# A change to a kernel

A Trainium2 kernel in raw Bass. Each change is traced through the code before it is run; then its result is given, and at the end why.

## The inputs

From the reference program:

~~~python
kernel_name = 'mk_sandwich_d1_jaxref_r4_b9a437'
~~~

The reference program's inputs, by name, type and shape:

~~~text
L0_attn_x: float32 [16, 512, 256]
L0_attn_w_q: float32 [256, 1024]
L0_attn_w_k: float32 [256, 1024]
L0_attn_w_v: float32 [256, 2048]
L0_attn_w_a: float32 [256, 16]
L0_attn_w_b: float32 [256, 16]
L0_attn_w_g: float32 [256, 2048]
L0_attn_w_out: float32 [2048, 256]
L0_attn_A_log: float32 [16]
L0_attn_dt_bias: float32 [16]
L0_attn_conv_q: float32 [1024, 4]
L0_attn_conv_k: float32 [1024, 4]
L0_attn_conv_v: float32 [2048, 4]
L0_attn_norm_w: float32 [128]
L0_ffn_Wv: float32 [256, 256]
L0_ffn_bv: float32 [256]
L0_ffn_Wg: float32 [8, 256]
L0_ffn_bg: float32 [8]
L0_ffn_Wp: float32 [8, 8, 256]
L0_ffn_alpha: float32 []
L0_ffn_g_r: float32 [8]
L0_ffn_b_r: float32 [8]
L0_ffn_g_c: float32 [8]
L0_ffn_b_c: float32 [8]
L0_ffn_W1: float32 [8, 32, 256]
L0_ffn_b1: float32 [8, 32]
L0_ffn_W2: float32 [8, 256, 32]
L0_ffn_b2: float32 [8, 256]
~~~

## The kernel

This version passes the check below. Parts that the changes do not touch are left out, as marked.

~~~python
from contextlib import ExitStack
import concourse.bass as bass
from concourse import mybir
ALU = mybir.AluOpType
ACT = mybir.ActivationFunctionType
AX = mybir.AxisListType
F32 = mybir.dt.float32
F16 = mybir.dt.float16
U32 = mybir.dt.uint32
P = 128
D = 256
KT = D // P
NB, T = 16, 512
H, DK, DV = 16, 64, 128
NP = H // 2
NIT = NP * NB
CH = T // P
NU = 2 * CH
# ... lines 19 to 21 left out
NTILE = NB * CH
E, INNER, PP = 8, 32, 8
COMPUTE = (mybir.EngineType.PE, mybir.EngineType.Activation, mybir.EngineType.DVE, mybir.EngineType.Pool)
EVERY = COMPUTE + (mybir.EngineType.SP,)
NEG = -1.0e30
LN_EPS = 1e-5
N_QKV = 2 * P + 2 * P
SLOT_ORDER = """
    a_silu1.1 c_acc0.3 c_sq1.3 c_KS2.3 c_m1.3 b_Ue01.2 b_Me40.2 b_V40.2 b_M11.2 c_R2.3 b_Me11.2 b_U40.2 b_kT.1 c_p1.3
# ... lines 31 to 37 stand in the diff
    d_rows.1 c_yTe2.3 y_xT.1 y_xf0.0 b_U31.2 b_bm51.2 a_silu2.1 b_M41.2 b_Me41.2 b_Tf0.1 a_tap31.1 b_Ue31.2 b_g0.1
    b_M00.1 c_u3.3 a_tap32.1 b_tg0.1 b_U41.2 b_V41.2 c_O3.3 b_Ue41.2 a_tap33.1 c_out2.3 b_Me00.1 b_Ve41.2 b_U00.1
    b_sg0.1 b_M51.2 b_lo0.1 b_V00.1 a_tanh3.1 b_qT.1 a_silu3.1 c_Z0.2 c_acc2.3 c_sq3.3 b_bm10.1 b_Ve00.1 x_bn0.4
    b_bm20.1 b_Me51.2 b_lo1.2 b_V51.2 b_kk1.1 b_Ve51.2 b_root.1 c_m3.3 c_p3.3 b_M10.1 b_Ue00.1 c_u0.2 b_sq1.1 b_U51.2
    b_Me10.1 b_P1.2 c_y3.3 c_yT3.3 b_bm30.1 x_x0.5 x_x1.5 b_ev10.1 c_SU0.2 b_n1.1 b_ev11.1 b_Ue51.2 c_yTe3.3 y_xf1.0
# ... lines 43 to 49 stand in the diff
""".split()
EXPERT_ORDER = """
    l_x o_sh1.6 t_idx.5 o_n1.6 t_gap.5 t_idxf.5 t_e2.5
    t_hot.5 t_den.5 t_sh0.5 q_cn.4 w_V1.5 h_th1.4 t_sh1.5 t_w.5 t_we.5 x_bn1.1 h_s0.4 w_turn.5 x_xT.3 w_T.5 h_z1.4
    r_sum.4 h_mm0.3 x_mv1.1 r_mean.4 w_b0.5 w_mm.5 o_sum.6 r_cen.4 r_cen2.4 w_b1.5 w_hw0.5 w_hw1.5 r_var.4 q_mm.3
    x_xf.2 w_out0.5 x_ve1.1 r_vare.4 r_rstd.4 q_b.3 q_sq.3 h_s1.4 w_out1.5 x_rs1.1 q_c2.3 o_bn0.5 r_n0.4 o_mv0.5
    r_n1.4 h_th0.3 o_ve0.5 r_score.4 h_z0.3 o_rs0.5 o_bn1.5 x_turn.2 h_mm1.3 r_bias.4 o_mv1.5 o_sh0.5 o_ve1.5
    o_store.6 o_rs1.5 x_sh1.1 x_sh0.2 x_y1.2 x_x1.3 x_bn0.0 x_mv0.1 x_ve0.1 x_rs0.1 t_max.4 o_n0.5 w_V0.4
""".split()
LATE_FROM = 2
def lags_of(order):
    return {step.split(".")[0]: int((step + ".0").split(".")[1]) for step in order}
# ... lines 62 to 75 left out
class Steps:
    def __init__(self, nc, ctx):
        self.nc, self.ctx, self.at, self.last, self.done_ahead = nc, ctx, {}, {}, set()
    def series(self, name, steps):
        sem = self.ctx.semaphore(name)
        self.last[name] = len(steps) - 1
        for k, step in enumerate(steps):
            self.at[step] = (sem, name, k, len(steps))
    def find(self, name):
        if name not in self.at:
            self.series(name, [name])
# ... lines 87 to 89 left out
    def done(self, instruction, name):
        sem, series, k, n = self.find(name)
        assert k == (self.last[series] + 1) % n, (name, self.last[series])
        self.last[series] = k
        instruction.then_inc(sem, 1)
    def loaded(self, dma, name):
        dma.then_inc(self.sem(name), 16)
    def need(self, eng, i, *names):
        if isinstance(i, int) and i < 0:
            return
        latest = {}
        for name in names:
            sem, series, k, n = self.find(name)
            if series not in latest or latest[series][1] < k:
                latest[series] = (sem, k, n, i - 1 if name in self.done_ahead else i)
        for sem, k, n, item in latest.values():
            if not isinstance(item, int) or item >= 0:
                eng.wait_ge(sem, item * n + (k + 1))
# ... lines 108 to 115 left out
class Chain:
    def __init__(self, nc, ctx, name, per):
        self.sem, self.per, self.k = ctx.semaphore(name), per, 0
# ... lines 119 to 166 left out
        for before in self.turn[name]:
# ... lines 168 to 173 left out
def make_constants(nc, ctx, sb):
# ... lines 175 to 177 left out
    def step(ins):
        ins.then_inc(s_const, 1)
        n[0] += 1
        pool.wait_ge(s_const, n[0])
    c = {}
    c["ident"] = sb("ident", [P, P], F32)
    c["ident16"] = sb("ident16", [P, P], F16)
    c["upper"] = sb("upper", [P, P], F32)
    for name in ("half", "minus_half"):
        c[name] = sb(name, [P, 16], F32)
    c["mask"] = sb("mask", [P, NLEV, P], F16)
# ... lines 189 to 195 stand in the diff
        v = view_of.rearrange("p (b t r) -> p b t r", t=2, r=size)[:, :, 1, :]
        step(pool.memset(v, value))
        yield
        step(pool.affine_select(out=v, in_=v, pattern=[[-2 * size, nblk], [0, size]], compare_op=ALU.is_ge,
                                fill=0.0, base=0, channel_multiplier=1))
        yield
        step(pool.affine_select(out=v, in_=v, pattern=[[2 * size, nblk], [0, size]], compare_op=ALU.is_ge,
                                fill=0.0, base=size - 1, channel_multiplier=-1))
        yield
    def build_later():
        yield
        step(pool.tensor_copy(c["ident16"][:], c["ident"][:]))
        yield
        step(pool.memset(c["upper"][:], 1.0))
        yield
        step(pool.affine_select(out=c["upper"][:], in_=c["upper"][:], pattern=[[1, P]], compare_op=ALU.is_ge,
                                fill=0.0, base=0, channel_multiplier=-1))
        yield
        step(pool.memset(c["mask"][:], 0.0))
# ... lines 215 to 217 left out
        step(pool.memset(c["first"][:], 0.0))
        yield
        yield from block_mask(c["first"][:], 1, -1.0)
        step(pool.tensor_tensor(c["first"][:], c["first"][:], c["ident16"][:], ALU.add))
        yield
        for lev in range(NLEV):
            step(pool.memset(c["bm"][:, lev], 0.0))
            yield
            step(pool.memset(c["m1"][:, lev, 0, :], 0.0))
            odd = lambda t: t.rearrange("p u (b k r) -> p u b k r", k=2, r=2 << lev)[:, :, :, 1, :]
# ... lines 228 to 236 stand in the diff
                            fill=0.0, base=0, channel_multiplier=1))
    step(pool.memset(c["still"][:], 0.0))
    for name, value in (("half", 0.5), ("minus_half", -0.5)):
        step(pool.memset(c[name][:], value))
    later = build_later()
    next(later)
    return c, s_const, n[0], later
NORM_ORDER = """
# ... lines 245 to 274 left out
def phase_norm(nc, c, later, x, w_ab, xT_dram, gate_tok, g_dram, w_dram, normw, a_log, dt_bias, acc, a, next_s,
               next_tiles, late):
    with Phase(nc) as ctx:
        sb = lambda name, shape, dt=F32: ctx.enter_context(nc.sbuf_tensor(name, shape, dt))
        pe, act, dve, pool, sp = nc.tensor, nc.scalar, nc.vector, nc.gpsimd, nc.sync
# ... lines 280 to 292 left out
        s.series("n_dve", ["n_bn", "n_mv", "n_ve"])
        s.series("g_act", ["g_abs", "g_exp", "g_th"])
# ... lines 295 to 299 left out
        def loads_later(t):
# ... lines 301 to 312 left out
            if t == 2:
                sp.dma_start(alog, a_log.partition_broadcast(P)).then_inc(s_small, 16)
                for j in range(4):
                    sp.dma_start(dtb[j * H:(j + 1) * H, :], dt_bias.unsqueeze(1)).then_inc(s_small, 16)
# ... lines 317 to 321 left out
        def tile(i):
# ... lines 323 to 348 left out
            if (yield "n_sh"):
# ... lines 350 to 352 left out
                s.done(dve.scalar_tensor_tensor(shift[p][:], mv[:, :, 0], -1.0, rstd[p][:], ALU.mult, ALU.mult), "n_sh")
# ... lines 354 to 360 left out
            if (yield "n_xq"):
# ... lines 362 to 364 left out
                s.done(pool.tensor_scalar(xn[p][:, k, :], x_in[q][:, k, :], rstd[p][:, k:k + 1], shift[p][:, k:k + 1],
                                          ALU.mult, ALU.add), "n_xq")
# ... lines 367 to 404 left out
        def decay(g):
# ... lines 406 to 410 left out
            tok = lambda n: gate_tok[n].rearrange("p (q x) -> p q x", q=NP)[:, :, 4 * g * NU:4 * (g + 1) * NU].rearrange(
# ... lines 412 to 445 left out
            if (yield "g_spt"):
# ... lines 447 to 451 left out
                for j in range(4):
                    ins = dve.tensor_tensor(by_chunk[:, :, j, :], of_batch(j),
                                            alog.unsqueeze(1).broadcast_to([P, CH, H]), ALU.mult)
# ... lines 455 to 499 left out
ATTN_LAST = NIT - NB
EARLY = 14
# ... lines 502 to 511 left out
EPS_Q = 4 * DK * DV * LN_EPS
def phase_delta(nc, c, a, normw, xT_dram, g_dram, gate_tok, acc, ctx, s, tiles, late, landing, s_raw, w_dram):
    with ctx:
        sb = lambda name, shape, dt=F32: ctx.enter_context(nc.sbuf_tensor(name, shape, dt))
        two = lambda name, shape, dt=F32: [sb(f"{name}{p}", shape, dt) for p in range(2)]
        bank = lambda name: ctx.enter_context(nc.psum_tensor(name, [P, 512], F32))
        pe, act, dve, pool, sp = nc.tensor, nc.scalar, nc.vector, nc.gpsimd, nc.sync
        REST = CH - 1
# ... lines 520 to 524 left out
        kq = two("kq", [P, 2, T])
        vch = sb("vch", [P, 2, T])
        cv = two("cv", [P, T])
        grow = sb("grow", [P, NU, P])
        gam = sb("gam", [P, REST, P])
        dec = sb("dec", [P, NU, P])
        sq = sb("sq", [P, T])
        ss = sb("ss", [P, 2, NU])
        rc = sb("rc", [P, NU])
        nk, kend = sb("nk", [P, NU]), sb("kend", [P, NU])
        bat = sb("bat", [P, 3, NU, P])
        bt = bat[:, 1]
# ... lines 537 to 544 stand in the diff
        root = two("root", [P, NU])
        epsq = two("epsq", [P, NU])
# ... lines 547 to 553 stand in the diff
        yT = sb("yT", [P, 2, P])
        sqo = sb("sqo", [P, 2, DV], F16)
        msq, rms = sb("msq", [P, NU]), sb("rms", [P, NU])
        x_stats, x_mv = sb("x_stats", [P, CH, 6]), sb("x_mv", [P, CH, 2])
        x_rstd, x_shift = sb("x_rstd", [P, CH]), sb("x_shift", [P, CH])
        y_stats, y_mv = sb("y_stats", [P, CH, 6]), sb("y_mv", [P, CH, 2])
        y_rstd, y_shift = sb("y_rstd", [P, CH]), sb("y_shift", [P, CH])
        x_in = [gate_tok[k][:, n * D:(n + 1) * D] for k in range(2) for n in range(3)]
        ps_a = [bank("ps_a0"), bank("ps_a1")]
        ps_b = bank("ps_b")
        halves = (bank("b0"), bank("b1"))
        bu, cs, co = late
        banks = Banks(s, [
            [(f"a_proj{j}", f"a_silu{j}") for j in (0, 2)] + [(f"b_kk{g}", f"b_ev{g}0") for g in range(2)]
            + [(f"c_out{m}", f"c_acc{m}") for m in (0, 2)],
            [(f"a_proj{j}", f"a_silu{j}") for j in (1, 3)] + [(f"b_kk{g}", f"b_ev{g}1") for g in range(2)]
            + [(f"c_out{m}", f"c_acc{m}") for m in (1, 3)],
            [("b_kT", "b_ktok"), ("b_qT", "b_n1")] + [(f"b_g{n}", f"b_sg{n}") for n in range(2)]
            + [(f"b_vT{h}", f"b_vtok{h}") for h in range(2)],
            [("b_Tq0", "b_T0")], [("b_Tq1", "b_T1")],
            [(f"b_U{l}{g}", f"b_Ue{l}{g}") for l in range(NLEV) for g in range(2)],
            [(f"c_KS{m}", f"c_R{m}") for m in range(1, CH)] + [(f"c_Z{m}", f"c_u{m}") for m in range(CH)]
            + [(f"c_SU{m}", f"c_S{m}") for m in range(CH - 1)],
            [(f"c_O{m}", f"c_yTe{m}") for m in range(CH)],
        ], LAG, NIT)
        free = banks.free
        for g in range(2):
            for name in ("b_M", "b_Me", "b_V", "b_Ve", "b_U", "b_Ue", "b_bm"):
                s.series(f"{name}.{g}", [f"{name}{l}{g}" for l in range(NLEV)])
        for j in range(4):
# ... lines 584 to 589 stand in the diff
        for name in ("x_y", "x_x"):
            s.series(name, [f"{name}{m}" for m in range(CH)])
        for name in ("c_SU", "c_S"):
            s.series(name, [f"{name}{m}" for m in range(CH - 1)])
        for name in ("c_Z", "c_u", "c_O", "c_sq", "c_m", "c_p", "c_y", "c_yT", "c_yTe", "c_out", "c_acc"):
            s.series(name, [f"{name}{m}" for m in range(CH)])
        def load_x(i, b, par):
            s.need(sp, i - 2, "a_proj0", "a_proj1", "a_proj2", "a_proj3", "b_g0", "b_g1")
            s.loaded(sp.dma_start(xin[par][:], xT_dram[bass.ds(b, 1)].rearrange("a p k t -> p (a k) t")),
                     f"xin_in{par}")
        def load_grow(hp, b):
            i = hp * NB + b
            row = lambda h: g_dram[bass.ds(b * H + hp * 2 + h, 1), :]
            s.need(sp, i - 1, "b_sel")
            units = grow[:].rearrange("p (k h) t -> p h k t", h=2)
            for h in range(2):
                s.loaded(sp.dma_start(units[:, h], row(h).rearrange("a (k t) -> (a k) t", t=P).partition_broadcast(P)),
                         f"grow_in{h}")
# ... lines 608 to 614 stand in the diff
                         f"gam_in{h}")
        def load_rows(hp, b):
            load_grow(hp, b)
            load_gam(hp, b)
        def load_pair(hp):
            i = hp * NB
            pair = w_qkv[bass.ds(hp, 1)].rearrange("a p n -> p (a n)")
            of_tile = lambda j: (wqkv[:, :, j * P:(j + 1) * P],
# ... lines 623 to 627 left out
            s.need(sp, i - 1, "a_tap03", "a_tap13", "a_tap23", "a_tap33")
# ... lines 629 to 641 left out
            if isinstance(hp, int):
# ... lines 643 to 647 left out
                for b in range(NB - 4, EARLY):
# ... lines 649 to 654 left out
        def load_residual(b):
            s.need(sp, ATTN_LAST - 1, "b_w1", "b_E0", "b_E1")
# ... lines 657 to 662 left out
        s.series("d_act", ["d_abs", "d_exp", "d_th", "d_ln", "d_rows"])
        s.series("d_dve", ["d_max", "d_add", "d_spt", "d_beta", "d_cums"])
        s.series("d_pe", ["d_turn", "d_cum", "d_rmm"])
# ... lines 666 to 668 left out
        def last_decay():
            g, HALF = NB // 4 - 1, P // 2
            z, gt, gr = bu, cs, co
# ... lines 672 to 675 left out
            tok = lambda n: gate_tok[n][:, 0:NIT * NU].rearrange("p (q x) -> p q x", q=NP)[:, :, 4 * g * NU:4 * (g + 1) * NU].rearrange(
# ... lines 677 to 690 left out
            if (yield "d_add"):
                s.need(dve, 0, "d_ln", "d_max")
                s.done(dve.tensor_tensor(at(soft, 0), at(soft, 0), at(grown, 0), ALU.add), "d_add")
            if (yield "d_turn"):
                s.need(pe, 0, "d_add", "d_th")
# ... lines 696 to 698 left out
                s.done(ins, "d_turn")
            if (yield "d_spt"):
                s.need(dve, 0, "d_turn")
                of_batch = lambda j: gt[:, 4 * j * H:4 * (j + 1) * H].rearrange("p (k r) -> p k r", k=CH)
                for j in range(4):
                    ins = dve.tensor_tensor(by_chunk[:, :, j, :], of_batch(j),
                                            alog.unsqueeze(1).broadcast_to([P, CH, H]), ALU.mult)
                s.done(ins, "d_spt")
            if (yield "d_beta"):
                s.need(dve, 0, "d_turn")
                s.done(dve.tensor_scalar(tok(1), by_pair(gt[:, 16 * H:32 * H]), 1.0, None, ALU.add), "d_beta")
            if (yield "d_cum"):
                s.need(pe, 0, "d_spt", "d_beta")
# ... lines 712 to 727 left out
        def compose():
            wv, wvn, w1e, bvb, wr, bvc, alpha, ew, made = raw_weights(acc)
            first, cross = halves[0], (halves[1], halves[0])
            tall = co[:, 400:480]
            if (yield "k_turn"):
# ... lines 733 to 739 left out
                pool.tensor_copy(bvb, bvc.unsqueeze(2).broadcast_to([P, KT, P])).then_inc(s_wq, 1)
            if (yield "k_cp"):
                dve.wait_ge(s_wp, 1)
                dve.tensor_copy(wvn, first[:].rearrange("p (m n) -> p m n", m=KT)).then_inc(s_wd, 1)
            if (yield "k_prod"):
# ... lines 745 to 769 left out
            if (yield "k_mix"):
# ... lines 771 to 775 left out
                pool.tensor_scalar(ew["b1h"], ew["b1c"], 0.5, None, ALU.mult).then_inc(s_wq, 1)
                pool.tensor_scalar(alpha, alpha, 1.0, 0.5, ALU.add, ALU.mult).then_inc(s_wq, 1)
                pool.tensor_tensor(ew["rowb"][:, 0:E], ew["rowb"][:, 0:E], part[:, 0, :], ALU.add).then_inc(s_wq, 1)
                pool.wait_ge(s_wq, 3)
                pool.tensor_scalar(part[:, 2, :], part[:, 2, :], alpha, None, ALU.mult).then_inc(s_wq, 1)
                pool.tensor_scalar(part[:, 4, :], part[:, 4, :], alpha, None, ALU.mult).then_inc(s_wq, 1)
# ... lines 782 to 785 left out
        def residual(i):
            b = i - ATTN_LAST
# ... lines 788 to 804 left out
            if (yield "x_rs"):
                s.need(pool, b, "x_ve")
                s.done(pool.tensor_tensor(x_rstd[:], x_rstd[:], c["minus_half"][:, 0:CH], ALU.pow), "x_rs")
            if (yield "x_sh"):
                s.need(dve, b, "x_rs")
                s.done(dve.scalar_tensor_tensor(x_shift[:], x_mv[:, :, 0], -1.0, x_rstd[:], ALU.mult, ALU.mult), "x_sh")
# ... lines 811 to 815 left out
        def first_experts():
# ... lines 817 to 825 left out
            if (yield "y_mv"):
                s.need(dve, 0, "y_bn1")
                settle(dve, still[:, 12:14])
                for m in range(CH):
                    ins = dve.bn_aggr(y_mv[:, m, :], y_stats[:, m, :])
                s.done(ins, "y_mv")
            if (yield "y_ve"):
                s.need(dve, 0, "y_mv")
                s.done(dve.tensor_scalar(y_rstd[:], y_mv[:, :, 1], LN_EPS, None, ALU.add), "y_ve")
            if (yield "y_rs"):
                s.need(pool, 0, "y_ve")
                s.done(pool.tensor_tensor(y_rstd[:], y_rstd[:], c["minus_half"][:, 0:CH], ALU.pow), "y_rs")
            if (yield "y_sh"):
                s.need(dve, 0, "y_rs")
                s.done(dve.scalar_tensor_tensor(y_shift[:], y_mv[:, :, 0], -1.0, y_rstd[:], ALU.mult, ALU.mult), "y_sh")
# ... lines 841 to 848 left out
            if (yield "y_turn"):
                s.need(pe, 0, "y_xf1")
                s.need(pe, last, "b_vtok0", "b_vtok1", "b_sg0", "b_sg1", "b_ktok", "b_n1", "b_T0")
# ... lines 852 to 860 left out
        def residual_add(i):
            b = i - ATTN_LAST
# ... lines 863 to 869 left out
        def stage_a(i, p):
            dest = [kq[p][:, p, :], kq[p][:, 1 - p, :], vch[:, 0, :], vch[:, 1, :]]
            hp = i // NB
            def project(j):
# ... lines 874 to 887 left out
                for r in range(1, TAPS):
                    if (yield f"a_tap{j}{r}"):
                        s.need(dve, i, f"a_tap{j}{r - 1}" if r > 1 else f"a_cv{j}")
                        if r == 1:
                            s.need_dma(dve, hp, "tap_in")
                        s.done(dve.scalar_tensor_tensor(y[:, r:], ps[:, 0:T - r], tap[:, j, TAPS - 1 - r:TAPS - r], y[:, r:],
                                                        ALU.mult, ALU.add), f"a_tap{j}{r}")
                if (yield f"a_tanh{j}"):
                    s.need(act, i, f"a_tap{j}{TAPS - 1}")
                    s.done(act.activation(ps[:], y[:], ACT.Tanh, scale=0.5), f"a_tanh{j}")
# ... lines 898 to 904 stand in the diff
            return [project(j) for j in range(4)]
        def stage_b(i, p):
            tok = lambda k: gate_tok[k][:, bass.ds(i * NU, NU)]
            col = lambda t, u: t[:, u:u + 1]
            units = lambda g: slice(4 * g, 4 * g + 4)
            in_units = lambda t: t[:].rearrange("p (u t) -> p u t", t=P)
            at = bat[:, 2 * p]
            def keys():
                if (yield "b_kT"):
                    s.need(pe, i, "a_silu1")
                    free(pe, i, "b_kT")
                    for m in range(CH):
                        ins = pe.transpose(ps_b[:, m * P:(m + 1) * P], kq[p][:, 1 - p, m * P:(m + 1) * P], c["ident"][:])
                    s.done(ins, "b_kT")
# ... lines 919 to 924 stand in the diff
                    s.need(dve, i - 1, "b_ss")
                    s.done(dve.tensor_reduce(ss[:, 0], sq[:].rearrange("p (u e) -> p u e", e=DK), AX.X, ALU.add), "b_n0")
                if (yield "b_ss"):
                    s.need(dve, i, "b_n0")
                    s.need(dve, i - 1, "b_root", "b_rc")
                    s.done(dve.tensor_scalar(nk[:], ss[:, 0], 4e-6, None, ALU.add), "b_ss")
                if (yield "b_rc"):
                    s.need(dve, i, "b_ss")
                    s.need(dve, i - 1, "b_w1")
                    s.done(dve.reciprocal(rc[:], nk[:]), "b_rc")
                if (yield "b_w1"):
                    s.need(dve, i, "b_rc")
                    s.need(dve, i - 2, "b_ev00", "b_ev01", "b_ev10", "b_ev11", "b_kw")
                    s.done(dve.tensor_tensor(w1[p][:], rc[:], tok(1), ALU.mult), "b_w1")
                if (yield "b_kw"):
                    s.need(pool, i, "b_w1", "b_E0", "b_E1")
                    s.need(pool, i - 1, "b_ktok")
                    s.done(pool.tensor_tensor(kend[:], w1[p][:], dec[:, :, P - 1], ALU.mult), "b_kw")
                if (yield "b_ktok"):
# ... lines 944 to 950 stand in the diff
            def roots():
                if (yield "b_root"):
                    s.need(pool, i, "b_ss")
                    s.need(pool, i - 2, "b_vtok0", "b_vtok1")
                    s.done(pool.tensor_tensor(root[p][:], nk[:], c["half"][:, 0:NU], ALU.pow), "b_root")
            def queries():
                if (yield "b_qT"):
                    s.need(pe, i, "a_silu0")
                    free(pe, i, "b_qT")
                    for m in range(CH):
                        ins = pe.transpose(ps_b[:, m * P:(m + 1) * P], kq[p][:, p, m * P:(m + 1) * P], c["ident"][:])
                    s.done(ins, "b_qT")
                if (yield "b_sq1"):
                    s.need(act, i, "b_qT")
                    s.done(act.activation(ps_b[:], ps_b[:], ACT.Square), "b_sq1")
                if (yield "b_n1"):
                    s.need(dve, i, "b_sq1")
                    s.need(dve, i - 1, "b_eps")
                    s.done(dve.tensor_reduce(ss[:, 1], ps_b[:].rearrange("p (u e) -> p u e", e=DK), AX.X, ALU.add), "b_n1")
# ... lines 970 to 973 left out
            def decays():
                if (yield "b_sel"):
                    s.need_dma(pool, i, "grow_in0")
                    s.need_dma(pool, i, "grow_in1")
                    s.need(pool, i - 1, "b_ev00", "b_ev01", "b_ev10", "b_ev11", "b_kw")
                    settle(pool, still[:, 0:2])
                    s.done(pool.affine_select(out=dec[:], in_=grow[:], pattern=[[0, NU], [1, P]], compare_op=ALU.is_ge,
                                              fill=NEG, base=0, channel_multiplier=-1), "b_sel")
                for g in range(2):
                    if (yield f"b_E{g}"):
                        s.need(act, i, "b_sel")
                        for u in range(4 * g, 4 * g + 4):
                            ins = act.activation(dec[:, u, :], dec[:, u, :], ACT.Exp,
                                                 bias=gate_tok[0][:, bass.ds(i * NU + u, 1)])
                        s.done(ins, f"b_E{g}")
            def decayed_kq():
                if (yield "b_gam"):
                    s.need_dma(act, i, "gam_in0")
                    s.need_dma(act, i, "gam_in1")
                    s.done(act.activation(gam[:], gam[:], ACT.Exp), "b_gam")
                if (yield "b_gend"):
# ... lines 995 to 1005 stand in the diff
                    s.need_dma_of(pe, i, "xin_in", p)
                    s.need_dma(pe, i // NB, "wg_in")
                    for m in range(2):
                        t = slice((2 * n + m) * P, (2 * n + m + 1) * P)
                        for k in range(KT):
                            ins = pe.matmul(ps_b[:, m * 2 * DV:(m + 1) * 2 * DV], xin[p][:, k, t], wg[:, k, :],
                                            start=k == 0, stop=k == KT - 1)
                    s.done(ins, f"b_g{n}")
# ... lines 1014 to 1018 left out
                if (yield f"b_sg{n}"):
                    s.need(dve, i, f"b_tg{n}")
                    s.done(dve.scalar_tensor_tensor(both, both, 1.0, ps_b[:], ALU.add, ALU.mult), f"b_sg{n}")
            def turn_v(h):
# ... lines 1023 to 1028 left out
                if (yield f"b_vtok{h}"):
                    s.need(dve, i, f"b_vT{h}", "b_root")
                    s.need(dve, i - 2, f"c_R{CH - 1}", "c_Z0")
                    scale = root[p][:].rearrange("p (c h) -> p c h", h=2)[:, :, h:h + 1].broadcast_to([P, CH, DV])
                    s.done(dve.tensor_tensor(vtok[p][:].rearrange("p (c h) e -> p c h e", h=2)[:, :, h, :],
                                             ps_b[:].rearrange("p (c e) -> p c e", e=DV), scale, ALU.mult), f"b_vtok{h}")
            def products(g):
                if (yield f"b_kk{g}"):
                    s.need(pe, i, "a_silu0", "a_silu1")
                    free(pe, i, f"b_kk{g}")
                    for n in range(2):
                        t = slice((2 * g + n) * P, (2 * g + n + 1) * P)
                        for k in range(2):
                            rows = slice(k * DK, (k + 1) * DK)
                            ins = pe.matmul(ps_a[k][:, n * 2 * P:(n + 1) * 2 * P], kq[p][rows, 1 - p, t],
                                            kq[p][rows, :, t], start=True, stop=True)
                            if n:
                                s.done(ins, f"b_kk{g}{k}")
            def scaled(g, k):
                ps = ps_a[k]
                if (yield f"b_ev{g}{k}"):
                    s.need(dve, i, f"b_kk{g}{k}", f"b_E{g}", "b_w1")
                    s.need(dve, i - 1, f"b_bm{NLEV - 1}{g}", f"b_lo{g}")
                    s.need(dve, i - 2, f"c_O{2 * g + 1}")
                    for n in range(2):
                        u = 4 * g + 2 * n + k
                        ins = dve.scalar_tensor_tensor(bat[:, p:p + 2, u, :],
                                                       ps[:, n * 2 * P:(n + 1) * 2 * P]
                                                       .rearrange("p (q t) -> p q t", q=2), col(w1[p], u),
                                                       dec[:, u, :].unsqueeze(1).broadcast_to([P, 2, P]),
                                                       ALU.mult, ALU.mult)
                    s.done(ins, f"b_ev{g}{k}")
            def masks(g):
                if (yield f"b_diag{g}"):
                    s.need(pool, i, f"b_ev{g}0", f"b_ev{g}1")
# ... lines 1064 to 1067 left out
                if (yield f"b_t2{g}"):
                    s.need(pool, i, f"b_diag{g}")
                    s.need(pool, i - 1, f"b_F{g}")
                    s.done(pool.tensor_tensor(tt[:, 1, units(g), :], bt[:, units(g), :],
                                              c["first"][:].unsqueeze(1).broadcast_to([P, 4, P]), ALU.mult), f"b_t2{g}")
                for l in range(NLEV):
                    if (yield f"b_bm{l}{g}"):
                        s.need(pool, i - 1, f"b_M{l}{g}")
                        s.done(pool.tensor_tensor(half_of(bm[:, l, units(g), :], l, 1), half_of(bt[:, units(g), :], l, 1),
                                                  half_of(c["mask"][:, l, :].unsqueeze(1).broadcast_to([P, 4, P]), l, 1),
                                                  ALU.mult), f"b_bm{l}{g}")
# ... lines 1079 to 1092 left out
            def invert(g):
                bank = halves[g]
                if (yield f"b_Tq{g}"):
                    s.need(pe, i, f"b_t2{g}")
                    free(pe, i, f"b_Tq{g}")
                    for k in range(4):
                        ins = pe.transpose(bank[:].bitcast(F16)[:, k * P:(k + 1) * P], tt[:, 1, 4 * g + k, :],
                                           c["ident16"][:])
                    s.done(ins, f"b_Tq{g}")
                if (yield f"b_Tf{g}"):
                    s.need(act, i, f"b_Tq{g}")
                    s.done(act.copy(tt[:, 0, units(g), :],
                                    bank[:].bitcast(F16)[:, 0:4 * P].rearrange("p (u t) -> p u t", t=P)), f"b_Tf{g}")
# ... lines 1106 to 1135 left out
                if (yield f"b_R{g}"):
                    s.need(dve, i, f"b_P{g}")
                    s.done(dve.tensor_tensor(r16[:, units(g), :], c["ident"][:].unsqueeze(1).broadcast_to([P, 4, P]),
                                             in_units(bank), ALU.subtract), f"b_R{g}")
                if (yield f"b_F{g}"):
                    s.need(pe, i, f"b_R{g}", f"b_Ue{NLEV - 1}{g}")
                    for k in range(4):
                        u = 4 * g + k
                        pe.matmul(bank[:, k * P:(k + 1) * P], r16[:, u, :], tt[:, 1, u, :], start=True, stop=False)
# ... lines 1145 to 1165 left out
            for g in range(2):
                threads += [gate(g), turn_v(g), products(g), scaled(g, 0), scaled(g, 1), masks(g), parts(g), invert(g),
                            grow_other(g)]
            return threads
        def stage_c(i, p):
            at = bat[:, 2 * p]
            k_in, q_in = 1 - p, p
            def recur():
# ... lines 1174 to 1183 stand in the diff
                            s.done(dve.tensor_tensor(rr[:], vtok[p][:, 2 * m:2 * m + 2, :],
                                                     cs[:, 0:2 * DV].rearrange("p (h e) -> p h e", h=2), ALU.subtract),
                                   f"c_R{m}")
                    if (yield f"c_Z{m}"):
                        if m == 0:
                            s.need(pe, i, "b_T0", "b_vtok0", "b_vtok1")
                        else:
                            s.need(pe, i, f"c_R{m}", f"b_T{m // 2}")
                        free(pe, i, f"c_Z{m}")
                        for h in range(2):
                            rhs = rr[:, h, :] if m else vtok[p][:, h, :]
                            ins = pe.matmul(cs[:, (2 + h) * DV:(3 + h) * DV], tinv[p][:, 2 * m + h, :], rhs, start=True,
                                            stop=True)
                        s.done(ins, f"c_Z{m}")
                    if (yield f"c_u{m}"):
                        s.need(act, i, f"c_Z{m}")
                        if m:
                            s.need(act, i, f"c_O{m - 1}")
                        else:
                            s.need(act, i - 1, f"c_O{CH - 1}")
                        s.done(act.copy(uu[:], cs[:, 2 * DV:4 * DV].rearrange("p (h e) -> p h e", h=2)), f"c_u{m}")
                    if m < CH - 1:
                        if (yield f"c_SU{m}"):
# ... lines 1207 to 1225 stand in the diff
                        if (yield f"c_S{m}"):
                            s.need(dve, i, f"c_SU{m}")
                            if m:
# ... lines 1229 to 1235 stand in the diff
                                ins = dve.scalar_tensor_tensor(state[:], state[:], gend[p][:, m - 1:m], new, ALU.mult,
                                                               ALU.add)
                            s.done(ins, f"c_S{m}")
            def emit(m):
                out, turned = co[:, 0:2 * DV], co[:, 2 * DV:4 * DV]
                col = lambda t, h: t[:, 2 * m + h:2 * m + h + 1]
                both = slice(2 * m, 2 * m + 2)
                if (yield f"c_sq{m}"):
                    s.need(act, i, f"c_O{m}")
                    s.need(act, i - 1, f"c_m{m}")
                    for h in range(2):
                        ins = act.activation(sqo[:, h, :], out[:, h * DV:(h + 1) * DV], ACT.Square, accum_out=col(msq, h))
# ... lines 1248 to 1255 left out
                if (yield f"c_y{m}"):
# ... lines 1257 to 1261 left out
                    for h in range(2):
                        e = slice(h * DV, (h + 1) * DV)
                        ins = dve.scalar_tensor_tensor(yy[:, h, :], out[:, e], col(rms, h), sg[p][:, m, e], ALU.mult,
                                                       ALU.mult)
# ... lines 1266 to 1278 left out
                if (yield f"c_out{m}"):
                    s.need(pe, i, f"c_yTe{m}")
                    s.need(pe, i // NB, "c_ws")
# ... lines 1282 to 1293 left out
            def scale():
                if (yield "c_ws"):
                    s.need_dma(pool, i // NB, "wo_in")
                    s.done(pool.tensor_scalar(wo[:], wo[:], normw[:, 0:1], 0.5 * DV ** 0.5, ALU.mult, ALU.mult), "c_ws")
            return [recur()] + [emit(m) for m in range(CH)] + ([scale()] if i % NB == 0 else [])
        def body(t, par):
# ... lines 1300 to 1304 left out
            if isinstance(t, int):
                for lag in (4, 5):
                    if ATTN_LAST <= t - lag < ATTN_LAST + EARLY:
# ... lines 1308 to 1313 left out
        def load_first():
# ... lines 1315 to 1323 left out
            sp.wait_ge(s_wq, 7)
            sp.wait_ge(s_wd, n_wd)
            sp.dma_start(w_dram, raw_weights(acc)[-1]).then_inc(s_made, 16)
            load_rows(0, 2)
            load_x(3, 3, 1)
            load_rows(0, 3)
            sp.wait_ge(s_last, 16)
            sp.wait_ge(s_made, 16)
            with sp.Fori(4, NB, 2) as b:
# ... lines 1333 to 1338 stand in the diff
        load_pair(NP - 1)
        s_early = ctx.semaphore("e_made_in")
        s.need(sp, NIT - 1, "a_proj0", "a_proj1", "a_proj2", "a_proj3")
        sp.dma_start(wq[:, 0:N_EW], w_dram).then_inc(s_early, 16)
        sp.wait_ge(s_early, 16)
        in_slots(NIT, LAGS, body)
        ctx.sems += [sem for sem, _ in landing]
        ctx.finish()
def build(nc, a, out):
    with ExitStack() as ctx:
        sb = lambda name, shape, dt=F32: ctx.enter_context(nc.sbuf_tensor(name, shape, dt))
# ... lines 1350 to 1358 left out
        with ExitStack() as gates:
            gate = lambda name, width: gates.enter_context(nc.sbuf_tensor(name, [P, width], F32))
            gate_tok = [gate(f"gate_tok{k}", NIT * NU + NU) for k in range(2)]
# ... lines 1362 to 1365 left out
            late = [gates.enter_context(nc.psum_tensor(n, [P, 512], F32)) for n in ("bu", "cs", "co")]
            landing, s_raw = phase_norm(nc, c, later, a["x"], a["w_ab"], xT_dram, [g[:, 0:NIT * NU] for g in gate_tok], g_dram, w_dram,
# ... lines 1368 to 1370 left out
def phase_experts(nc, c, a, made, xT, acc, out):
    with Phase(nc) as ctx:
        sb = lambda name, shape, dt=F32: ctx.enter_context(nc.sbuf_tensor(name, shape, dt))
        two = lambda name, shape, dt=F32: [sb(f"{name}{p}", shape, dt) for p in range(2)]
        bank = lambda name: ctx.enter_context(nc.psum_tensor(name, [P, 512], F32))
        pe, act, dve, pool, sp = nc.tensor, nc.scalar, nc.vector, nc.gpsimd, nc.sync
# ... lines 1377 to 1388 left out
        x_in = two("e_x", [P, CH, D])
# ... lines 1390 to 1392 left out
        rv, pv = two("e_rv", [P, CH, 2, E]), sb("e_pv", [P, CH, E * PP])
# ... lines 1394 to 1398 left out
        top, idx = sb("e_top", [P, CH, 8]), sb("e_idx", [P, CH, 8], U32)
# ... lines 1400 to 1405 left out
        hz, hth, hw = sb("e_hz", [P, KT, T]), sb("e_hth", [P, KT, T]), two("e_hw", [P, KT, T])
        yo = two("e_yo", [P, CH, D])
# ... lines 1408 to 1418 left out
        for k in range(2):
            s.series(f"x_dve{k}", [f"x_bn{k}", f"x_mv{k}", f"x_ve{k}", f"x_sh{k}"])
        for k in range(2):
            s.series(f"o_dve{k}", [f"o_bn{k}", f"o_mv{k}", f"o_ve{k}", f"o_sh{k}"])
        s.series("r_dve", ["r_sum", "r_mean", "r_cen", "r_cen2", "r_var", "r_vare", "r_n0", "r_n1", "r_score", "r_bias"])
        s.series("t_dve", ["t_max", "t_idx", "t_gap", "t_idxf", "t_hot", "t_den", "t_sh0", "t_sh1", "t_w", "t_we"])
        for name in ("h_mm", "h_th", "h_z", "h_s", "w_hw", "w_V", "w_b", "w_out"):
            s.series(name, [f"{name}{k}" for k in range(2)])
# ... lines 1427 to 1451 left out
        def load(i, p):
            if (yield "l_x"):
                s.need(sp, i - EARLY - 2, "x_x1")
# ... lines 1455 to 1457 left out
        def spreads(i, n, k, chunks, sums, mvk, vek, rsk, shk, reader):
# ... lines 1459 to 1473 left out
            if (yield shk):
                s.need(dve, n, rsk)
                s.done(dve.scalar_tensor_tensor(shift[:, k, chunks], mv[:, k, chunks, 0], -1.0, rstd[:, k, chunks], ALU.mult,
                                                ALU.mult),
                       shk)
        def late_residual(i, p):
            n = i - EARLY
# ... lines 1481 to 1486 left out
            yield from spreads(i, n, 0, slice(0, CH), ["x_bn0"], "x_mv0", "x_ve0", "x_rs0", "x_sh0", "x_y1")
# ... lines 1488 to 1496 left out
        def norm_x(i, p):
            tiles = acc[:, bass.ds(i * CH, CH), :]
            if (yield "x_bn1"):
                s.need(dve, i - 1, "x_mv1")
                s.need(dve, i - EARLY, "x_x1")
# ... lines 1502 to 1504 left out
            yield from spreads(i, i, 1, slice(0, CH), ["x_bn1"], "x_mv1", "x_ve1", "x_rs1", "x_sh1", "x_xf")
# ... lines 1506 to 1524 left out
        def router_products(i, p):
# ... lines 1526 to 1533 left out
            if (yield "q_b"):
# ... lines 1535 to 1538 left out
                bias = rowb[:].unsqueeze(1).broadcast_to([P, CH, NR])
# ... lines 1540 to 1549 left out
            if (yield "q_cn"):
                s.need(pool, i, "q_c2")
                s.need(pool, i - 2, "r_score")
                s.done(pool.tensor_tensor(rv[p][:, :, 1, :], c2[:],
                                          c["half"][:].unsqueeze(1)[:, :, 0:E].broadcast_to([P, CH, E]), ALU.pow),
                       "q_cn")
        def hidden(i, p, m):
# ... lines 1557 to 1571 left out
            if (yield f"h_s{m}"):
                s.need(dve, i, f"h_z{m}", f"h_th{m}")
                s.need(dve, i - 2, "w_out1")
                s.done(dve.scalar_tensor_tensor(hw[p][:, m, :], hth[:, m, :], 1.0, hz[:, m, :], ALU.add, ALU.mult),
                       f"h_s{m}")
        def route(i, p):
            flat = rv[p][:].rearrange("p c k e -> p (c k) e")
            along = lambda t: t[:].unsqueeze(2).broadcast_to([P, 2 * CH, E])
# ... lines 1580 to 1584 left out
            if (yield "r_mean"):
                s.need(dve, i, "r_sum")
                s.done(dve.tensor_scalar(total[:], total[:], 1.0 / E, None, ALU.mult), "r_mean")
# ... lines 1588 to 1590 left out
            if (yield "r_cen2"):
                s.need(dve, i, "r_cen")
                s.done(dve.tensor_tensor(cen2[:], flat, flat, ALU.mult), "r_cen2")
# ... lines 1594 to 1596 left out
            if (yield "r_vare"):
                s.need(dve, i, "r_var")
                s.done(dve.tensor_scalar(var[:], var[:], 1.0 / E, LN_EPS, ALU.mult, ALU.add), "r_vare")
# ... lines 1600 to 1603 left out
            if (yield "r_n0"):
                s.need(dve, i, "r_rstd")
                s.done(dve.tensor_tensor(flat, flat, along(var), ALU.mult), "r_n0")
            if (yield "r_n1"):
                s.need(dve, i, "r_n0")
                s.done(dve.tensor_tensor(pairs, pairs, gains.unsqueeze(1).broadcast_to([P, CH, 2 * E]), ALU.mult),
# ... lines 1610 to 1613 left out
            if (yield "r_bias"):
                s.need(dve, i, "r_score")
                s.done(dve.tensor_tensor(score[:], score[:], rows[:, 3, :].unsqueeze(1).broadcast_to([P, CH, E]), ALU.add),
# ... lines 1617 to 1642 left out
            if (yield "t_hot"):
                s.need(dve, i, "t_idxf")
                for k in range(2):
                    ins = dve.tensor_tensor(hot[:, k], expert[:], idxf[:, :, k:k + 1].broadcast_to([P, CH, E]),
# ... lines 1647 to 1654 left out
            if (yield "t_sh1"):
                s.need(dve, i, "t_sh0")
                s.done(dve.tensor_tensor(share[:, :, 1], share[:, :, 0], e2[:], ALU.mult), "t_sh1")
            if (yield "t_w"):
                s.need(dve, i, "t_hot", "t_sh1")
                for k in range(2):
                    ins = dve.tensor_tensor(hot[:, k], hot[:, k], share[:, :, k:k + 1].broadcast_to([P, CH, E]), ALU.mult)
                s.done(ins, "t_w")
            if (yield "t_we"):
                s.need(dve, i, "t_w")
                s.need(dve, i - 1, "w_turn")
                both = lambda k: hot[:, k].unsqueeze(2).broadcast_to([P, CH, 2, E])
# ... lines 1667 to 1686 left out
            for m in range(KT):
                if (yield f"w_hw{m}"):
                    s.need(dve, i, "w_mm", f"h_s{m}")
                    s.done(dve.tensor_tensor(hw[p][:, m, :], hw[p][:, m, :], wb[m][:], ALU.mult), f"w_hw{m}")
        def values(i, p, half):
            o = [ob[2 * half + k][:, 0:D] for k in range(2)]
            tok = [slice((2 * half + k) * P, (2 * half + k + 1) * P) for k in range(2)]
# ... lines 1694 to 1725 left out
        def finish(i, p, half):
            yield from spreads(i, i, 2, slice(2 * half, 2 * half + 2), [f"o_bn{half}"], f"o_mv{half}", f"o_ve{half}",
# ... lines 1728 to 1742 left out
        def body(t):
            threads = []
            for lag in range(E_LAGS + 1):
                i, p = t - lag, (t + lag) % 2
                late = EARLY + (i - LATE_FROM) // 2
                if EARLY <= late < NB and (i - LATE_FROM) % 2 == 0:
# ... lines 1749 to 1805 left out
~~~

## The check

Each version is built for the chip and then run in the instruction-level simulator with its race detector on. The run must end, and the outputs must be finite and agree with the reference within bounds. A version can fail by a data race, a semaphore race, a deadlock, NaN or inf, wrong values, a read of memory that it has not written, or a refusal by the build. The simulator fills memory that was never written with NaN and refuses most reads of bytes that still belong to an earlier tile. The race detector takes semaphore waits and drains, with what follows from them, as order. Queue order serves between TensorE's matmuls and transposes, except in the row-tile case below; on another engine it does not order a compute instruction's write after an earlier compute instruction's read, whatever the distance. It also counts as data races, when nothing orders them, two engines on one PSUM bank and 32-partition quadrant, reads included; two matmuls from different row tiles of one tiling mode into one bank and quadrant; and two Pool instructions in which different Q7 cores both read or both write the same 16 partitions, the cores being counted from each operand's start partition. A wait on an engine's compute instruction covers its earlier compute instructions. Most reads of SBUF or PSUM bytes last written under another tensor's name are refused, padding included.

## Change 1, to the kernel above

~~~diff
--- before.py
+++ after.py
@@ -31,7 +31,7 @@
     b_Ve40.2 c_Z2.3 y_turn.1 b_Ue40.2 b_sq0.1 d_ln.1 k_out.1 b_V11.2 c_y1.3 b_n0.1 b_M50.2 b_U11.2 c_u2.3 c_yT1.3
     b_Ve11.2 y_bn0.0 y_bn1.0 b_Me50.2 b_kk0.1 b_V50.2 b_M21.2 b_Ue11.2 b_ss.1 c_yTe1.3 b_Me21.2 b_U50.2 c_SU2.3 b_rc.1
     k_mix.1 x_mv.5 x_ve.5 c_O2.3 b_bm41.2 b_Ve50.2 b_w1.1 b_P0.2 x_rs.5 b_V21.2 b_Ue50.2 b_ev00.1 b_E1.1 b_ev01.1
-    b_kw.1 c_S2.3 d_add.1 b_Ve21.2 y_mv.0 y_ve.0 b_U21.2 a_proj2.1 d_turn.1 b_ktok.1 d_spt.1 d_beta.1 b_R0.2 c_sq2.3
+    b_kqs1.2 b_kw.1 c_S2.3 d_add.1 b_Ve21.2 y_mv.0 y_ve.0 b_U21.2 a_proj2.1 d_turn.1 b_ktok.1 d_spt.1 d_beta.1 b_R0.2 c_sq2.3
     c_m2.3 c_KS3.3 c_out1.3 d_cum.1 d_rmm.1 c_p2.3 b_M31.2 c_y2.3 y_rs.0 x_sh.5 b_Ue21.2 a_cv2.1 a_tap21.1 b_F0.2
     c_yT2.3 x_y0.5 x_y1.5 b_diag0.1 b_vT0.2 b_t20.1 c_acc1.3 a_tap22.1 c_R3.3 y_sh.0 b_Me31.2 b_T0.2 a_tap23.1
     d_cums.1 b_V31.2 b_gam.1 b_hi0.1 a_tanh2.1 a_proj3.1 b_Ve31.2 c_Z3.3 k_end.1 b_Tq0.1 b_bm00.1 b_vtok0.2 a_cv3.1
@@ -43,7 +43,7 @@
     b_V10.1 b_Ve10.1 b_U10.1 d_abs.0 d_max.0 d_exp.0 d_th.0 a_proj0 x_y2.5 x_y3.5 b_bm40.1 c_O0.2 b_diag1.1 a_cv0
     b_M20.1 c_S0.2 b_R1.2 x_bn1.4 c_out3.3 b_Ue10.1 b_sel b_eps.1 b_Me20.1 x_x2.5 a_tap01 c_sq0.2 c_m0.2 b_gend.1
     c_KS1.2 c_acc3.3 c_p0.2 b_vT1.1 b_E0 b_V20.1 a_tap02 b_U20.1 b_F1.2 b_T1.2 c_R1.2 a_proj1 k_turn.0 c_Z1.2 b_t21.1
-    b_bm01.1 b_bm11.1 b_kqs.1 c_ws.2 b_Ue20.1 b_Ve20.1 b_M30.1 b_Tq1.1 a_tap03 k_cp.0 k_prod.0 c_y0.2 a_tanh0 b_bm21.1
+    b_bm01.1 b_bm11.1 b_kqs0.1 c_ws.2 b_Ue20.1 b_Ve20.1 b_M30.1 b_Tq1.1 a_tap03 k_cp.0 k_prod.0 c_y0.2 a_tanh0 b_bm21.1
     b_vtok1.1 c_yT0.2 a_cv1 b_Me30.1 a_silu0 b_Tf1.1 b_hi1.1 c_yTe0.2 b_g1.1 a_tap11 c_u1.2 a_tap12 b_V30.1 a_tap13
     x_bn2.4 b_M01.1 b_Ve30.1 b_U30.1 b_tg1.1 c_SU1.2 b_sg1.1 x_bn3.4 c_O1.2 b_M40.1 b_Me01.1 b_V01.1 b_Ue30.1 b_U01.1
     c_out0.2 b_bm31.1 c_S1.2 b_bm50.1 b_Ve01.1 x_x3.5 a_tanh1
@@ -189,7 +189,7 @@
     c["first"] = sb("first", [P, P], F16)
     c["bm"] = sb("bm", [P, NLEV, NU, P], F16)
     c["m1"] = sb("m1", [P, NLEV, NU, P], F16)
-    c["ktok"] = [sb(f"ktok{p}", [P, CH - 1, 4, DK]) for p in range(2)]
+    c["ktok"] = [sb(f"ktok{p}", [P, CH - 1, 2, DK]) for p in range(2)]
     c["still"] = sb("still", [P, 16], F32)
     def block_mask(view_of, size, value):
         nblk = P // (2 * size)
@@ -228,9 +228,6 @@
             step(pool.tensor_copy(odd(c["m1"][:, lev, 0:1, :]), odd(c["ident16"][:].unsqueeze(1))))
             yield
             step(pool.tensor_copy(c["m1"][:, lev, 1:NU, :], c["m1"][:, lev, 0:1, :].broadcast_to([P, NU - 1, P])))
-            yield
-        for p in range(2):
-            step(pool.memset(c["ktok"][p][:], 0.0))
             yield
     step(pool.memset(c["ident"][:], 1.0))
     step(pool.affine_select(out=c["ident"][:], in_=c["ident"][:], pattern=[[-1, P]], compare_op=ALU.is_equal,
@@ -537,8 +534,8 @@
         bm, m1, still = c["bm"], c["m1"], c["still"]
         tt = sb("tt", [P, 2, NU, P], F16)
         bhi, blo = sb("bhi", [P, NU, P], F16), sb("blo", [P, NU, P], F16)
-        r16 = sb("r16", [P, NU, P], F16)
-        kqs = two("kqs", [P, 2, REST, P])
+        r16 = sq[:].bitcast(F16).rearrange("p (u t) -> p u t", t=P)
+        kqs = two("kqs", [P, 2, 2, REST, P])
         ktok = c["ktok"]
         vtok = two("vtok", [P, NU, DV])
         w1 = two("w1", [P, NU])
@@ -547,7 +544,7 @@
         gend = two("gend", [P, REST])
         sg = two("sg", [P, CH, 2 * DV])
         tinv = two("tinv", [P, NU, P])
-        state = sb("state", [P, 2, DV])
+        state = sb("state", [P, DV])
         rr = sb("rr", [P, 2, DV])
         uu = sb("uu", [P, 2, DV])
         yy = sb("yy", [P, 2, DV])
@@ -584,6 +581,7 @@
             s.series(f"a_tap.{j}", [f"a_tap{j}{r}" for r in range(1, TAPS)])
         for name in ("c_KS", "c_R"):
             s.series(name, [f"{name}{m}" for m in range(1, CH)])
+        s.series("b_kqs", ["b_kqs0", "b_kqs1"])
         s.series("x_dve", [f"x_bn{m}" for m in range(CH)] + ["x_mv", "x_ve", "x_sh"])
         s.series("y_dve", ["y_bn0", "y_bn1", "y_mv", "y_ve", "y_sh"])
         s.series("y_act", ["y_xf0", "y_xf1", "y_xT"])
@@ -608,7 +606,7 @@
         def load_gam(hp, b):
             i = hp * NB + b
             row = lambda h: g_dram[bass.ds(b * H + hp * 2 + h, 1), :]
-            s.need(sp, i - 1, "b_kqs", "b_gend")
+            s.need(sp, i - 1, "b_kqs1", "b_gend")
             for h in range(2):
                 s.loaded(sp.dma_start(gam[h * DK:(h + 1) * DK],
                                       row(h).rearrange("a (k t) -> (a k) t", t=P)[1:CH].partition_broadcast(DK)),
@@ -898,7 +896,7 @@
                 if (yield f"a_silu{j}"):
                     s.need(dve, i, f"a_tanh{j}")
                     if j < 2:
-                        s.need(dve, i - 2, "b_kqs", "b_kk00", "b_kk01", "b_kk10", "b_kk11", "b_qT" if j == 0 else "b_kT")
+                        s.need(dve, i - 2, "b_kqs1", "b_kk00", "b_kk01", "b_kk10", "b_kk11", "b_qT" if j == 0 else "b_kT")
                     else:
                         s.need(dve, i - 1, f"b_vT{j - 2}")
                     s.done(dve.scalar_tensor_tensor(dest[j], ps[:], 1.0, y[:], ALU.add, ALU.mult), f"a_silu{j}")
@@ -919,6 +917,7 @@
                 if (yield "b_sq0"):
                     s.need(act, i, "b_kT")
                     s.need(act, i - 1, "b_n0")
+                    s.need(act, i - 2, "b_F0", "b_F1")
                     s.done(act.activation(sq[:], ps_b[:], ACT.Square), "b_sq0")
                 if (yield "b_n0"):
                     s.need(dve, i, "b_sq0")
@@ -944,7 +943,7 @@
                     s.need(dve, i, "b_kw")
                     s.need(dve, i - 2, f"c_SU{CH - 2}")
                     rest = 2 * REST
-                    s.done(dve.tensor_tensor(ktok[p][:, :, 0:4:3, :],
+                    s.done(dve.tensor_tensor(ktok[p][:],
                                              ps_b[:, 0:rest * DK].rearrange("p (c h e) -> p c h e", h=2, e=DK),
                                              kend[:, 0:rest].rearrange("p (c h) -> p c h", h=2).unsqueeze(3)
                                              .broadcast_to([P, REST, 2, DK]), ALU.mult), "b_ktok")
@@ -995,11 +994,21 @@
                     s.need(act, i, "b_gam")
                     s.need(act, i - 2, f"c_S{CH - 2}")
                     s.done(act.copy(gend[p][:], gam[:, :, P - 1]), "b_gend")
-                if (yield "b_kqs"):
-                    s.need(pool, i, "b_gam", "a_silu0", "a_silu1")
-                    s.need(pool, i - 2, f"c_O{CH - 1}")
-                    s.done(pool.tensor_tensor(kqs[p][:], kq[p][:, :, P:].rearrange("p n (c t) -> p n c t", t=P),
-                                              gam[:].unsqueeze(1).broadcast_to([P, 2, REST, P]), ALU.mult), "b_kqs")
+                for h in range(2):
+                    if (yield f"b_kqs{h}"):
+                        s.need(pool, i, "b_gam", "a_silu0", "a_silu1")
+                        s.need(pool, i - 2, f"c_O{CH - 1}")
+                        if h:
+                            s.need(pool, i, "b_bm41")
+                            if 0 <= i - 3 - ATTN_LAST < EARLY:
+                                s.need(pool, i - 3 - ATTN_LAST, "x_rs")
+                        else:
+                            s.need(pool, i, "b_bm11")
+                        d = slice(h * DK, (h + 1) * DK)
+                        s.done(pool.tensor_tensor(kqs[p][d, h], kq[p][d, :, P:].rearrange("p n (c t) -> p n c t", t=P),
+                                                  gam[d].unsqueeze(1).broadcast_to([DK, 2, REST, P]), ALU.mult),
+                               f"b_kqs{h}")
+                        s.need(pool, i, f"b_kqs{h}")
             def gate(n):
                 if (yield f"b_g{n}"):
                     free(pe, i, f"b_g{n}")
@@ -1174,10 +1183,11 @@
                 for m in range(CH):
                     if m:
                         if (yield f"c_KS{m}"):
-                            s.need(pe, i, f"c_S{m - 1}", "b_kqs")
+                            s.need(pe, i, f"c_S{m - 1}", "b_kqs1")
                             free(pe, i, f"c_KS{m}")
-                            ins = pe.matmul(cs[:, 0:2 * DV], kqs[p][:, k_in, m - 1, :],
-                                            state[:].rearrange("p h e -> p (h e)"), start=True, stop=True)
+                            for h in range(2):
+                                ins = pe.matmul(cs[:, h * DV:(h + 1) * DV], kqs[p][:, h, k_in, m - 1, :], state[:],
+                                                start=True, stop=True)
                             s.done(ins, f"c_KS{m}")
                         if (yield f"c_R{m}"):
                             s.need(dve, i, f"c_KS{m}", "b_vtok0", "b_vtok1")
@@ -1207,19 +1217,18 @@
                             s.need(pe, i, f"c_u{m}", "b_ktok")
                             free(pe, i, f"c_SU{m}")
                             for h in range(2):
-                                ins = pe.matmul(cs[:, h * DV:(h + 1) * DV],
-                                                ktok[p][:, m, 2 * h:2 * h + 2, :].rearrange("p b e -> p (b e)"), uu[:, h, :],
+                                ins = pe.matmul(cs[h * DK:(h + 1) * DK, 0:DV], ktok[p][:, m, h, :], uu[:, h, :],
                                                 start=True, stop=True)
                             s.done(ins, f"c_SU{m}")
                     if (yield f"c_O{m}"):
-                        s.need(pe, i, f"c_u{m}", "b_kqs", f"b_ev{m // 2}0", f"b_ev{m // 2}1")
+                        s.need(pe, i, f"c_u{m}", "b_kqs1", f"b_ev{m // 2}0", f"b_ev{m // 2}1")
                         if m:
                             s.need(pe, i, f"c_S{m - 1}")
                         free(pe, i, f"c_O{m}")
                         for h in range(2):
                             e = slice(h * DV, (h + 1) * DV)
                             if m:
-                                pe.matmul(co[:, e], kqs[p][:, q_in, m - 1, :], state[:, h, :], start=True, stop=False)
+                                pe.matmul(co[:, e], kqs[p][:, h, q_in, m - 1, :], state[:], start=True, stop=False)
                             ins = pe.matmul(co[:, e], at[:, 2 * m + h, :], uu[:, h, :], start=m == 0, stop=True)
                         s.done(ins, f"c_O{m}")
                     if m < CH - 1:
@@ -1229,7 +1238,7 @@
                                 s.need(dve, i, f"c_O{m}", "b_gend")
                             else:
                                 s.need(dve, i - 1, f"c_O{CH - 1}")
-                            new = cs[:, 0:2 * DV].rearrange("p (h e) -> p h e", h=2)
+                            new = cs[:, 0:DV]
                             if m == 0:
                                 ins = dve.tensor_copy(state[:], new)
                             else:
@@ -1333,6 +1342,9 @@
                 for par in range(2):
                     load_x(b + par, b + par, par)
                     load_rows(0, b + par)
+        for p in range(2):
+            for h in range(2):
+                dve.memset(kqs[p][(1 - h) * DK:(2 - h) * DK, h], 0.0)
         load_first()
         with sp.Fori(1, NP - 1) as hp:
             load_pair(hp)
~~~

### Trace

1. Hunks in order:
 - `SLOT_ORDER` gains `b_kqs1.2` before `b_kw.1`, and `b_kqs.1` becomes `b_kqs0.1`.
 - `ktok` shrinks from `[P,3,4,64]` to `[P,3,2,64]`, and its zero memsets go.
 - `r16` becomes an F16 view of `sq`; `kqs` grows a head axis; `state` becomes `[P,DV]`.
 - A series `b_kqs` of two steps is added. `load_gam` and `a_silu` wait on `b_kqs1`.
 - `b_sq0` waits on `b_F0`, `b_F1` of item i-2. `b_ktok` writes the whole tensor.
 - `b_kqs` is split into two Pool instructions of 64 partitions with extra waits.
 - `c_KS`, `c_SU`, `c_O` and `c_S` take the new shapes. DVE memsets zero half of each `kqs[p][:, h]`.

2. Constants. After the removal the `for lev` loop still ends with `step(...)` and a `yield`, at the same indentation. `b_ktok` now writes `ktok[p][:]`, `[P,3,2,64]`, from 384 PSUM columns: 3*2*64 = 384, which agrees. `c_SU` waits on `b_ktok` and reads `ktok[p][:, m, h, :]`. No byte needs the old zeros.

3. The `r16` view. `sq` is 512*4 = 2048 bytes and `r16` was 8*128*2 = 2048, so the view fits, under the one name `sq`. Can `b_R0` (DVE, item t-2) overwrite `sq` while `b_n0` (DVE, item t-1) reads it? In slot t the order is `b_sq0.1`, `b_n0.1`, `b_ss.1`, later `b_R0.2`. `b_ss` carries `s.need(dve, i, "b_n0")`, a real completion wait on DVE before `b_R0`. That closes the write after read, and the ACT write with it.

4. The other direction: `b_sq0` of item t in slot t+1 overwrites `r16` of item t-2. The new `s.need(act, i - 2, "b_F0", "b_F1")` names item t-2, whose PE reads sit later in slot t. The wait covers `b_R0` and `b_R1` as well, since each `b_F` waits on its `b_R`. For items 0 and 1 the negative index returns early and no such reader exists.

5. Series order. Slot 1 runs `kqs0(0)`; slot 2 runs `kqs1(0)`, then `kqs0(1)`; slot t runs `kqs1(t-2)`, then `kqs0(t-1)`; slot 129 ends with `kqs1(127)`. The steps alternate, so `done`'s assert holds. The count after `kqs1(i)` is 2i+2, as `need` computes.

6. Pool cores. Cores count from the operand start, so `kqs1`, starting at partition 64, puts core 0 on 64-79, where full-width instructions use core 4. Are its neighbours ordered? Just before it in the slot, Pool has `b_bm41.2` and `x_rs.5`. The `b_M`, `b_V`, `b_U` families work through PSUM banks, which Pool cannot touch; `b_w1` and `b_ev` are DVE and `b_E1` is ACT. The need on `b_bm41` at item i is the same slot and covers all earlier Pool work. For `x_rs` the item is t-5-112 = i-3-112, as coded. After it, `s.need(pool, i, "b_kqs1")` holds Pool before `b_kw`. `kqs0` is preceded by `b_bm11.1` and followed by its own wait.

7. Does `0 <= i - 3 - ATTN_LAST < EARLY` work if i is a register value? `in_slots` is left out. Nearby `if i % NB == 0` already takes a Python decision on i, so some plain decision is possible there, but the printed lines do not settle it. This remains a risk.

8. Deadlock: SP's `load_gam(i)` now waits for `kqs1(i-1)`, in the middle of slot i+1. Its consumer `b_gam.1` for item i lies later in that slot. SP then issues `load_x(i+1)` and `load_grow(i+1)`, used by `a_proj0` and `b_sel`, lag 0 and also later in slot i+1. `a_silu0(i)` needs `kqs1(i-2)`, earlier in slot i. `kqs0(i)` needs `c_O3(i-2)`, a lag 3 step standing earlier in slot i+1. No cycle shows; parts of `load_first` are left out.

9. Zeros in `kqs`. For h=0 the memset covers partitions 64:128; for h=1 it covers 0:64. Pool writes the complementary `d` rows, so the writes are disjoint and each read byte has a writer. Is the PE read ordered after the DVE memset, which has no increment? `c_KS1` waits on `c_S0`, a later DVE instruction, and a wait on it covers the earlier memsets; `c_O1` does likewise. Against earlier phase tensors at these addresses, the protecting lines in `Phase` are left out.

10. Arithmetic. `state` stacks head h on rows 64h:64h+64. `kqs[:, h, k_in]` is zero on the other head's rows, so K=128 against `[P,128]` yields head h alone into 128 columns of `cs`. `c_O` does the same with `q_in`. `gend` per partition already belongs to the head of those rows, because `gam` is loaded per `h * DK`.

11. `c_SU` writes `cs[0:64, 0:128]` and `cs[64:128, 0:128]`, from 64 weight columns each. The Trainium skill (TensorE: Matmul & The Clock Gate) takes the column tile from the output's start partition, among 0/32/64/96, so 0 and 64 are legal. Both contract over 128 partitions, so there are no separate row tiles. By the PSUM page `start` clears bits only, so `c_Z` data in columns 256:512 survives. `new = cs[:, 0:DV]` is wholly written.

12. Space: `kqs` +6144 bytes, `ktok` -3072, `r16` -2048, `state` -512, net +512 per partition. The total cannot be formed, but the growth is small.

13. Weighing: no certain fault appears. The riskiest new access is the reuse of `sq` as `r16`, closed by `s.need(dve, i, "b_n0")` in `b_ss` and the new need on `b_F0`, `b_F1`. The offset-64 Pool instruction is closed by waits on both sides. What remains are the unseen phase entry before the memsets and the Python comparison on i. The forecast is that the version passes.

Verdict before the run: it passes the check (chance of passing: 77 in 100).

### Result

The version passed the check.

## Why change 1 passed

A near version was refused by the build:

~~~text
AssertionError: ran out of SBUF while allocating tensor yT (dt.float32[128, 2, 128]); need 1024B, have 96B (base=229248, top=229344)
  line 1806, in kernel: build(nc, aps, out)
  line 1373, in build: phase_delta(nc, c, a, normw, xT_dram, g_dram, gate_tok, acc, delta, delta_s, tiles, late, landing, s_raw, w_dram)
  line 551, in phase_delta: yT = sb("yT", [P, 2, P])
  line 512, in <lambda>: sb = lambda name, shape, dt=F32: ctx.enter_context(nc.sbuf_tensor(name, shape, dt))
~~~

From that version to this one:

~~~diff
--- before.py
+++ after.py
@@ -535,5 +535,5 @@
         tt = sb("tt", [P, 2, NU, P], F16)
         bhi, blo = sb("bhi", [P, NU, P], F16), sb("blo", [P, NU, P], F16)
-        r16 = sb("r16", [P, NU, P], F16)
+        r16 = sq[:].bitcast(F16).rearrange("p (u t) -> p u t", t=P)
         kqs = two("kqs", [P, 2, 2, REST, P])
         ktok = c["ktok"]
@@ -918,4 +918,5 @@
                     s.need(act, i, "b_kT")
                     s.need(act, i - 1, "b_n0")
+                    s.need(act, i - 2, "b_F0", "b_F1")
                     s.done(act.activation(sq[:], ps_b[:], ACT.Square), "b_sq0")
                 if (yield "b_n0"):
@@ -998,8 +999,15 @@
                         s.need(pool, i, "b_gam", "a_silu0", "a_silu1")
                         s.need(pool, i - 2, f"c_O{CH - 1}")
+                        if h:
+                            s.need(pool, i, "b_bm41")
+                            if 0 <= i - 3 - ATTN_LAST < EARLY:
+                                s.need(pool, i - 3 - ATTN_LAST, "x_rs")
+                        else:
+                            s.need(pool, i, "b_bm11")
                         d = slice(h * DK, (h + 1) * DK)
                         s.done(pool.tensor_tensor(kqs[p][d, h], kq[p][d, :, P:].rearrange("p n (c t) -> p n c t", t=P),
                                                   gam[d].unsqueeze(1).broadcast_to([DK, 2, REST, P]), ALU.mult),
                                f"b_kqs{h}")
+                        s.need(pool, i, f"b_kqs{h}")
             def gate(n):
                 if (yield f"b_g{n}"):
@@ -1337,5 +1345,5 @@
         for p in range(2):
             for h in range(2):
-                pool.memset(kqs[p][(1 - h) * DK:(2 - h) * DK, h], 0.0)
+                dve.memset(kqs[p][(1 - h) * DK:(2 - h) * DK, h], 0.0)
         load_first()
         with sp.Fori(1, NP - 1) as hp:
~~~

The tightest place is SBUF. Per partition, `kqs` grows from 6144 to 12288 bytes, `ktok` falls from 6144 to 3072 and `state` from 1024 to 512. With a separate `r16` of 2048 bytes the net is +2560, and the near version stopped at `yT`: "need 1024B, have 96B". The line `r16 = sq[:].bitcast(F16)...` gives those 2048 bytes back, so 2144 remain at `yT`. `yT` and the printed tensors after it (`sqo`, `msq`, `rms`, the x and y statistics) take 1920, which leaves 224 if rounding adds nothing.

The rule, from the message, is that each tensor must fit below `top=229344`. The sharing then needs order, which the code gives. `b_ss` waits for `b_n0` before the later `b_R0` and `b_R1` on DVE overwrite `sq`. `s.need(act, i - 2, "b_F0", "b_F1")` holds the next `b_sq0` until PE has read `r16`.

The near version also lacked the waits around the half-width `b_kqs` steps and put the memsets on Pool. Its build stopped first, so their effect is not run. By the stated Pool rule, the step starting at partition 64 uses other cores than full-width neighbours. The waits on `b_bm41`, `x_rs` and the step itself order it.

On a chip. No chip run of this version is shown, and a pass in the simulator leaves that open.

The trace in hindsight. The forecast was right. Steps 3 and 4 decided the sharing of `sq`, and step 6 the Pool cores; their reasons hold. 

Step 12 counts +512 bytes correctly but leaves the space question open as small growth; the near version's message shows that this margin was the critical one and that the alias made the fit. The result settles the plain decision on `i` in step 7, the cycle doubt in step 8 and, in the simulator, the phase entry in step 9. Steps 7, 8 and 9 rested partly on left-out lines.

To carry over. When a change enlarges one SBUF tensor and turns another into a view of a live buffer, recount the bytes both with and without the view, then check the waits in both directions between the two uses.
